# A change to a kernel

A Trainium2 kernel in raw Bass. Each change is traced through the code before it is run; then its result is given, and at the end why.

## The inputs

The reference program's inputs, by name, type and shape:

~~~text
x: float32 [8, 256, 144]
cond_1152: float32 [8, 144]
L0_cond_W_qkv: float32 [144, 432]
L0_cond_b_qkv: float32 [432]
L0_cond_W_proj: float32 [144, 144]
L0_cond_b_proj: float32 [144]
L0_cond_W_fc1: float32 [144, 576]
L0_cond_b_fc1: float32 [576]
L0_cond_W_fc2: float32 [576, 144]
L0_cond_b_fc2: float32 [144]
L0_cond_W_ada: float32 [144, 864]
L0_cond_b_ada: float32 [864]
L1_cond_P: float32 [144, 64]
L1_cond_W: float32 [2016, 144]
L1_cond_b: float32 [2016]
~~~

## The kernel

This version passes the check below. Parts that the changes do not touch are left out, as marked.

~~~python
from contextlib import ExitStack
import concourse.bass as bass
from concourse import mybir
F32 = mybir.dt.float32
BF16 = mybir.dt.bfloat16
ACT = mybir.ActivationFunctionType
ALU = mybir.AluOpType
AX = mybir.AxisListType
def cond_seq_program(nc, x, cond_t, w_qkv, w_rests, w_proj, w_fc1, w_fc2, w_ada, p_mat, p_t, w_rot, out):
    B, L, C = x.shape
    H = 16
    D = C // H
    FF = w_fc1.shape[1]
    R = p_mat.shape[1]
    NV = R * R
    VC = w_rot.shape[1]
    LT = L // 128
    NT = B * LT
    CB = C - 128
    QC = 96
    NQ = 2 * C // QC
    FC = FF // 128
    FL = FF - 128 * FC
    G = H // 4
    H2 = H // 2
    SR = 6 * CB + 3
    KS = 6 * D
    ATT_SCALE = float(D) ** -0.5
    ATT_EPS = 1e-6
    SQUARINGS = 14
# ... lines 31 to 37 stand in the diff
    PAIR_STEPS = 12
    ctx = ExitStack()
    with ctx:
        def sb(name, shape, dt=F32):
            return ctx.enter_context(nc.sbuf_tensor(name, shape, dt))
        def pb(name, shape, dt=F32):
            return ctx.enter_context(nc.psum_tensor(name, shape, dt))
        def sem(name):
            return ctx.enter_context(nc.semaphore(name))
        scr_ada = nc.dram_tensor("scr_ada", [B, 6 * C], F32, kind="Internal").ap()
        scr_v = nc.dram_tensor("scr_v", [B, R, R], F32, kind="Internal").ap()
        scr_qk = nc.dram_tensor("scr_qk", [3, 2 * C, L], BF16, kind="Internal").ap()
        ident = sb("ident", [128, 128])
        identb = sb("identb", [128, 128], BF16)
        half_i = sb("half_i", [2 * R, BP, R])
        below = sb("below", [R, R])
        onesb = sb("onesb", [3 * H2 * 2, L], BF16)
# ... lines 55 to 70 left out
        wrT_a = sb("wrT_a", [128, NV])
        late = sb("late", [128, NV])
        wrT_b = late[0:CB + 1, :]
# ... lines 74 to 82 left out
        msr = sb("msr", [128, B, 4, CB])
# ... lines 84 to 88 left out
        idle = sb("idle", [128, 512], BF16)
# ... lines 90 to 95 left out
        efs = wrT_a[0:R, B * C:B * C + B * R].rearrange("p (b n) -> p b n", b=B)
        fq = wrT_a[:, 0:B * C].rearrange("p (b n) -> p b n", b=B)
# ... lines 98 to 155 left out
        ps = [ps2[:, i, :] for i in range(2)]
# ... lines 157 to 161 left out
        up_bank = [pst[0][:, 0:2, :].rearrange("p a l -> p (a l)"), pst[0][:, 2:4, :].rearrange("p a l -> p (a l)"), ps[0], ps[1]]
        st_bank = [pst[0][:, 2 * i:2 * i + 2, :].rearrange("p a l -> p (a l)") for i in range(2)]
        S = {}
        def s(name):
            if name not in S:
                S[name] = sem(name)
            return S[name]
# ... lines 169 to 192 left out
        def chain_steps(t, n):
            at = PROLOGUE_STEPS + (t + 1) * NS + n
            return range(at, at + 1) if at < CHAIN else range(0)
        def mlp_steps(t, i):
            at = PROLOGUE_STEPS + (B + 1) * NS + PAIR_STEPS * t + i
            return range(at, at + 1) if at < CHAIN else range(0)
        BASIS_TURN = (R - PROLOGUE_STEPS) // NS - 1
# ... lines 200 to 233 left out
        def _(pe):
            mm = nc.tensor.matmul
            tr = nc.tensor.transpose
            def project(o, a, b, wa, wb):
                mm(o, a, wa, start=True, stop=False)
                return mm(o, b, wb, start=False, stop=True)
            def eliminate(k):
                pe.wait_ge(s("g_ready"), k + 1)
                mm(m4[0:R, 0:R + 1], ident[0:R, k:k + 1].to_broadcast([R, R]), gm[:, k:k + R + 1], start=True, stop=True).then_inc(s("g_row"), 1)
            def basis(i):
# ... lines 244 to 246 left out
                elif i == 1:
                    pe.wait_ge(s("linvT_ready"), 1)
                    mm(m4[0:R, 0:C], linvT[:, :], pT[:, :], start=True, stop=True).then_inc(s("qtu_filled"), 1)
# ... lines 250 to 253 left out
            def reflect(k):
                pe.wait_ge(s("sign_ready"), k + 1)
                mm(m4[0:R, 0:R - k], ident[0:R, k:k + 1].to_broadcast([R, R]), qst[:, k:R], start=True, stop=True).then_inc(s("pivot_row"), 1)
            def chain(steps):
                for i in steps:
                    if i < R - 1:
                        eliminate(i)
                    elif i < R - 1 + N_BASIS:
                        basis(i - (R - 1))
                    else:
                        reflect(i - (R - 1) - N_BASIS)
            def quarters(bank, a, b, cols, n, part):
                for i in range(4):
                    at = slice(cols + n * i, cols + n * i + n)
                    if part == 0:
                        last = mm(bank[32 * i:32 * i + 32, 0:n], siluT[:, 0, :], a[:, at], start=True, stop=False)
                    else:
                        last = mm(bank[32 * i:32 * i + 32, 0:n], siluT[0:CB + 1, 1, :], b[0:CB + 1, at], start=False, stop=True)
                return last
            def conditioning(part):
                if part == 0:
                    pe.wait_ge(s("wada_loaded"), 32)
                last = quarters(st_bank[0], wada_a, wada_b, 0, 6 * C // 4, part)
                if part:
                    last.then_inc(s("ada_filled"), 1)
            def modulation_columns(k):
                if k == 0:
                    pe.wait_ge(s("silu_ready"), 2)
                    pe.wait_ge(s("wada_first"), 32)
                silu_a, silu_b = siluT[:, 0, 0:B], siluT[0:CB + 1, 1, 0:B]
                for i in range(2):
                    at = C * (3 * k + i)
                    main = slice(4 * B * k + B * i, 4 * B * k + B * i + B)
                    last = project(st_bank[1][:, main], wada_a[:, at:at + 128], wada_b[:, at:at + 128], silu_a, silu_b)
                    if k == 0:
                        last = project(st_bank[1][0:CB, B * (2 + i):B * (3 + i)], wada_a[:, at + 128:at + C], wada_b[:, at + 128:at + C], silu_a, silu_b)
                last.then_inc(s("adaT_filled"), 1)
            def modulation_rests():
                pe.wait_ge(s("own_ready"), 4)
                mm(ps[0][:, :], ones[:, :], own[:, :, :, :].rearrange("a b i c -> a (b i c)"), start=True, stop=True).then_inc(s("msr_filled"), 1)
            def entries(i, bank):
                if i == 0:
                    pe.wait_ge(s("wr_loaded"), 16 * (NV // VC + 1))
                m = claim(pe, bank, "v", i)
                quarters(m, wrT_a, wrT_b, 2048 * i, 512, 0)
                filled(quarters(m, wrT_a, wrT_b, 2048 * i, 512, 1), "v", i)
# ... lines 300 to 305 left out
            def square_matrix(bank):
                pe.wait_ge(s("aa_ready"), 2)
                m = claim(pe, bank, "a2", 0)
                for p in range(BP):
                    for half in (slice(0, R), slice(R, 2 * R)):
                        last = mm(m[half, R * p:R * p + R], aa[half, p, 1, :], aa[half, p, 0, :], start=True, stop=True)
                filled(last, "a2", 0)
            def times_square(bank):
                pe.wait_ge(s("qq_ready"), 2)
                m = claim(pe, bank, "e0", 0)
                for p in range(BP):
                    for e in range(2):
                        for half in (slice(0, R), slice(R, 2 * R)):
                            at = (2 * p + e) * R
                            last = mm(m[half, at:at + R], a2[half, p, :], qq[half, p, e, :], start=True, stop=True)
                filled(last, "e0", 0)
            def square(n, bank):
                pe.wait_ge(s("ef_ready"), n + 1)
                m = claim(pe, bank, "square", n)
                for p in range(BP):
                    for e in range(2):
                        for half in (slice(0, R), slice(R, 2 * R)):
                            at = (2 * p + e) * R
                            last = mm(m[half, at:at + R], ef[half, p, 1 - e, :], ef[half, p, e, :], start=True, stop=True)
                filled(last, "square", n)
            def rotate_basis(i, bank):
                pe.wait_ge(s("efs_ready"), 2)
                m = claim(pe, bank, "fq", i)
                for j, b in enumerate(range(3 * i, min(3 * i + 3, B))):
                    for half in (slice(0, R), slice(R, 2 * R)):
                        last = mm(m[half, C * j:C * j + C], efs[:, b, :], qt[:, :], start=True, stop=True)
                filled(last, "fq", i)
            def transpose_h(n, bank):
                m = claim(pe, bank, "hT", n)
                pe.wait_ge(s("normed"), n + 1)
                for lt in range(LT):
                    last = tr(m[:, 128 * lt:128 * lt + 128], hb[:, n % 2, lt, 0:128], ident[:, :])
                if n < 1:
                    filled(last, "hT", n)
                    for lt in range(LT):
                        last = tr(ps[1][0:CB, 128 * lt:128 * lt + 128], hb[:, n % 2, lt, 128:C], ident[:, :])
                    last.then_inc(s("hTf_filled"), 1)
                    return
                if n == 1:
                    pe.wait_ge(s("identb_ready"), 1)
                pe.wait_ge(s("h_parts"), n)
                for lt in range(LT):
                    last = tr(m[0:SR, L + 64 * lt:L + 64 * lt + 64].bitcast(BF16), hr[:, n % 2, lt, :], identb[:, :])
                filled(last, "hT", n)
            def qk(name, chunks, b, bank, part=None):
                if part in (None, 0):
                    await_drain(pe, "hT", b)
                    claim(pe, bank, name, b)
                    if b < 1:
                        pe.wait_ge(s("hTf_ready"), 1)
                        pe.wait_ge(s("wqkv_loaded"), 32)
                m = shared[bank]
                for c in chunks:
                    cols = slice(QC * c, QC * c + QC)
                    if b < 1:
                        last = project(m[0:QC, (c % 2) * L:(c % 2) * L + L], wqkv_a[:, cols], wqkv_b[:, cols], hTa[:, 0, :], hTf)
                        continue
                    last = project(m[0:QC, (c % 2) * L:(c % 2) * L + L], wqkv_a[:, cols], wqkv_r[:, cols], hTa[:, b % 4, :], hTr[:, b % 4, :])
                if part in (None, 1):
                    filled(last, name, b)
            def values(b, bank):
                m = claim(pe, bank, "values", b)
                for lt in range(LT):
                    rows = slice(128 * lt, 128 * lt + 128)
                    if b < 1:
                        last = project(m[:, C * lt:C * lt + C], hTa[:, 0, rows], hTf[:, rows], wqkv_a[:, 2 * C:3 * C], wqkv_b[:, 2 * C:3 * C])
                        continue
                    last = project(m[:, C * lt:C * lt + C], hTa[:, b % 4, rows], hTr[:, b % 4, rows], wqkv_a[:, 2 * C:3 * C], wqkv_r[:, 2 * C:3 * C])
                filled(last, "values", b)
            def maxima(b, n):
# ... lines 381 to 383 left out
                u = NS * b + n
                if u:
                    pe.wait_ge(s("max_done"), u)
                for i in range(2):
                    for e in range(2):
                        ins = mm(ps[e][:, L * i:L * i + L], qs[64 * e:64 * e + KS, b % 3, 2 * g + i, 128 * lt:128 * lt + 128],
# ... lines 390 to 397 left out
            def scores(t, n):
                g, mt = divmod(n, LT)
                u = NS * t + n
                if n in (0, NS // 2):
                    pe.wait_ge(s("shift_loaded"), 64 * t + 32 * (n // (NS // 2) + 1))
                if u:
                    pe.wait_ge(s("exp_done"), u)
                for i in range(2):
                    for e in range(2):
                        last = mm(pst[0][:, 2 * e + i, :], ks[64 * e:64 * e + KS + 2, t % 3, 2 * g + i, 128 * mt:128 * mt + 128],
                                  qs[64 * e:64 * e + KS + 2, t % 3, 2 * g + i, :], start=True, stop=True)
                last.then_inc(s("scores_filled"), 1)
            def weighted(t, g, bank):
# ... lines 411 to 416 left out
                for mt in range(LT):
                    n = 2 * g + mt
                    pe.wait_ge(s("exp_done"), NS * t + n + 1)
                    columns = ve[:, t % 3, mt, :, :].rearrange("p h e -> p (h e)")
                    for j in range(4):
                        i, e = divmod(j, 2)
                        last = mm(m[32 * j:32 * j + 32, 0:L], columns[:, 32 * (4 * g + j) - 16 * second:][:, 0:32], pex[:, n % 4, 2 * e + i, :],
# ... lines 424 to 444 left out
            def projection(t, bank):
                await_drain(pe, "oc", t)
                m = claim(pe, bank, "proj", t)
                for lt in range(LT):
                    rows = slice(128 * lt, 128 * lt + 128)
                    last = project(m[:, C * lt:C * lt + C], oTa[:, rows], oTb[:, rows], wp[:, 0, :], wp[:, 1, :])
                filled(last, "proj", t)
            def turn_a(t):
                for n in range(NS):
                    if real(t + 1):
                        maxima(t + 1, n)
                    if t == 0 and n == 0:
                        pe.wait_ge(s("ada_copied"), 4)
                        pe.wait_ge(s("adaT_ready"), 3)
                    if real(t):
                        scores(t, n)
# ... lines 461 to 478 stand in the diff
                        if real(t):
                            shift(t, 1, 5)
                        if real(t - 1):
                            by_token(t - 1, 0, 6)
                        if t >= 0 and real(t + 2):
                            values(t + 2, 7)
                        if t == EXPM:
                            transpose_upper(5)
                    if n == 2:
                        if real(t - 1):
                            by_token(t - 1, 1, 5)
                        if real(t):
                            weighted(t, 0, 7)
                    if n == 3:
                        transpose_h(t + 3, 6)
                        if t == EXPM:
# ... lines 495 to 500 left out
                    if n == 5:
                        if real(t + 3):
                            qk("qk2", (2,), t + 3, 6)
                        if real(t + 1) and t >= 0:
                            shift(t + 1, 0, 5)
                        if t == EXPM:
                            times_square(5)
                    if n == 6:
                        if real(t):
                            weighted(t, 2, 7)
                        if real(t + 3):
                            qk("qk01", (0, 1), t + 3, 6)
                    if (t, n) in SQUARES:
                        square(SQUARES[t, n], 5)
                    if n == 7 and real(t - 1):
                        projection(t - 1, 6)
                    if (t, n) in ENTRIES:
                        entries(ENTRIES[t, n], 5)
# ... lines 519 to 524 stand in the diff
            pe.wait_ge(s("p_loaded"), 32)
            pe.wait_ge(s("gm_ready"), 2)
            mm(m4[0:R, 0:R], pa[:, :], pa[:, :], start=True, stop=False)
# ... lines 528 to 546 stand in the diff
                if t == 1:
                    pe.wait_ge(s("wp_loaded"), 16)
                turn_a(t)
            def up_projection(p, part):
                if part == 0:
                    for b in (2 * p, 2 * p + 1):
                        await_drain(pe, "hT", B + b)
                slots = slice(2 * (p % 2), 2 * (p % 2) + 2)
                chunks = range(2 * part, min(2 * part + 2, FC + 1))
                at = (FC + 1) * p + chunks[-1]
                if at >= 4:
                    pe.wait_ge(s("gelu_done"), at - 3)
                for h, w, first in ((hTa, wfc1_a, True), (hTr, wfc1_r, False)):
                    for c in chunks:
                        m = up_bank[((FC + 1) * p + c) % 4]
                        if c < FC:
                            last = mm(m, w[:, 128 * c:128 * c + 128], h[:, slots, :], start=first, stop=not first)
                            continue
                        for lt in range(LT):
                            last = mm(m[64 * lt:64 * lt + FL, 0:256], w[:, 128 * FC:FF], h[:, slots, 128 * lt:128 * lt + 128], start=first, stop=not first)
# ... lines 567 to 571 left out
            def down_projection(b, lt):
# ... lines 573 to 577 left out
                for c in range(FC + 1):
                    last = mm(m7[:, C * lt:C * lt + C], gT[b // 2 % 2][:, c, b % 2, 128 * lt:128 * lt + 128], wfc2[:, c + lt * (c == FC), :], start=(c == 0), stop=(c == FC))
                if lt == LT - 1:
                    filled(last, "fc2", b)
            def coordinates(b):
                await_drain(pe, "x2T", b)
                m = claim(pe, 6, "z", b)
                for lt in range(LT):
                    mm(m[R * lt:R * lt + R, 0:128], qa[:, :], x2Ta[:, 128 * lt:128 * lt + 128], start=True, stop=False)
                for lt in range(LT):
                    last = mm(m[R * lt:R * lt + R, 0:128], qb[:, :], x2Tb[:, 128 * lt:128 * lt + 128], start=False, stop=True)
                filled(last, "z", b)
            def rotation(p, banks):
                m = [claim(pe, banks[lt], f"w{lt}", p) for lt in range(LT)]
                for i in range(2):
                    for lt in range(LT):
                        half = slice(R * lt, R * lt + R)
                        ins = mm(m[lt][:, C * i:C * i + C], zT[half, 2 * p + i, :], fq[half, 2 * p + i, :], start=True, stop=True)
# ... lines 596 to 600 left out
            pe.wait_ge(s("exp_done"), NS * B)
            pe.wait_ge(s("max_done"), NS * B)
# ... lines 603 to 608 left out
            for u in range(PAIRS):
                more = u + 1 < PAIRS
                chain(mlp_steps(u, 0))
                if more:
                    up_projection(u + 1, 0)
                chain(mlp_steps(u, 1))
# ... lines 615 to 618 left out
                chain(mlp_steps(u, 2))
# ... lines 620 to 622 left out
                chain(mlp_steps(u, 3))
                if u:
                    coordinates(2 * u - 1)
                chain(mlp_steps(u, 4))
                down_projection(2 * u, 1)
                chain(mlp_steps(u, 5))
# ... lines 629 to 631 left out
                    transpose_h(B + 2 * u + 4, 5)
                chain(mlp_steps(u, 6))
                down_projection(2 * u + 1, 0)
                chain(mlp_steps(u, 7))
                x2_channels(2 * u)
                chain(mlp_steps(u, 8))
                down_projection(2 * u + 1, 1)
                chain(mlp_steps(u, 9))
                if more:
                    up_projection(u + 1, 2)
                if 2 * u + 5 < B:
                    transpose_h(B + 2 * u + 5, 5)
                chain(mlp_steps(u, 10))
                coordinates(2 * u)
                chain(mlp_steps(u, 11))
            chain(mlp_steps(PAIRS, 0))
# ... lines 648 to 654 stand in the diff
            pe.wait_ge(s("fq_ready"), 3)
            await_drain(pe, "z", B - 1)
            for p in range(BP):
                rotation(p, (5 + 2 * p % 3, 5 + (2 * p + 1) % 3))
        @block.vector
        def _(dve):
            steps = [0]
            def then(ins):
                steps[0] += 1
                ins.then_inc(s("dve_step"), 1)
                dve.wait_ge(s("dve_step"), steps[0])
            def eliminate(k):
                dve.wait_ge(s("g_row"), k + 1)
                then(nc.vector.reciprocal(gp[:, 0:1], m4[0:R, 0:1]))
                then(nc.vector.tensor_scalar(gp[:, 1:2], gm[:, k:k + 1], gp[:, 0:1], below[:, k:k + 1], ALU.mult, ALU.mult))
                nc.vector.scalar_tensor_tensor(out=gm[:, k + 1:k + R + 1], in0=m4[0:R, 1:R + 1], scalar=gp[:, 1:2], in1=gm[:, k + 1:k + R + 1],
# ... lines 671 to 704 left out
            def chain(steps):
                for i in steps:
                    if i < R - 1:
                        eliminate(i)
                    elif i < R - 1 + N_BASIS:
                        basis(i - (R - 1))
                    else:
                        reflect(i - (R - 1) - N_BASIS)
# ... lines 713 to 736 left out
            def modulation_columns(k):
                dve.wait_ge(s("adaT_filled"), k + 1)
                dve.wait_ge(s("one_more_ready"), 2)
                nc.vector.tensor_tensor(adaT[:, 2 * k:2 * k + 2, :].rearrange("p i b -> p (i b)"), st_bank[1][:, 4 * B * k:4 * B * k + 2 * B],
                                        one_more[:, 0:2, :].rearrange("p i b -> p (i b)"), ALU.add).then_inc(s("adaT_ready"), 1)
                if k == 0:
                    nc.vector.tensor_tensor(adaTr[:, :, :].rearrange("p i b -> p (i b)"), st_bank[1][0:CB, 2 * B:4 * B],
                                            one_more[0:CB, 0:2, :].rearrange("p i b -> p (i b)"), ALU.add).then_inc(s("adaT_ready"), 1)
            def last_channels():
# ... lines 746 to 748 left out
                nc.vector.tensor_scalar(hTf[0:CB, :], ps[1][0:CB, 0:L], adaTr[:, 1, 0:1], adaTr[:, 0, 0:1], ALU.mult, ALU.add).then_inc(s("hTf_ready"), 1)
            def rest_of(name, b, c0, n):
                m = await_fill(dve, name, b)
                dve.wait_ge(s("hi_ready"), 2 * b + (1 if name == "qk2" else 2))
# ... lines 753 to 759 left out
            def batch_rows():
                dve.wait_ge(s("ada_filled"), 1)
                for k in range(2):
                    for i in range(2):
                        at = C * (3 * k + i) + 128
                        quarter, col = divmod(at, 6 * C // 4)
                        rest = st_bank[0][32 * quarter:32 * quarter + B, col:col + CB]
                        nc.vector.scalar_tensor_tensor(out=own[:, :, 2 * k + i, :], in0=rest.unsqueeze(1).to_broadcast([B, B, CB]), scalar=float(i),
                                                       in1=ident[0:B, 0:B].unsqueeze(2).to_broadcast([B, B, CB]), op0=ALU.add, op1=ALU.mult).then_inc(s("own_ready"), 1)
            def statistics(tiles, name):
                for t in tiles:
                    ins = nc.vector.bn_stats(bst[:, t, :], xin[:, t, :])
                then(ins)
                for t in tiles:
                    ins = nc.vector.bn_aggr(mv[:, t, :], bst[:, t, :])
                ins.then_inc(s(name), 1)
# ... lines 776 to 828 left out
            def maximum(b, n):
                g, lt = divmod(n, LT)
                dve.wait_ge(s("max_filled"), NS * b + n + 1)
                if b and n % (NS // 2) == 0:
                    dve.wait_ge(s("shift_ready"), 2 * (b - 1) + n // (NS // 2) + 1)
                nc.vector.tensor_reduce(nm[:, lt, :, 2 * g:2 * g + 2], ps2[:, :, :].rearrange("p e (h l) -> p e h l", h=2),
                                        AX.X, ALU.max, negate=True).then_inc(s("max_done"), 1)
            def shift(b, hf):
                dve.wait_ge(s("max_done"), NS * b + 4 * hf + 4)
# ... lines 838 to 860 left out
            def mlp_statistics(b):
                dve.wait_ge(s("x1_ready"), b + 1)
                statistics(range(LT * b, LT * b + LT), "mv2_ready")
            def turn_a(t):
                for n in range(NS):
                    if real(t + 1):
                        maximum(t + 1, n)
                    chain(chain_steps(t, n))
# ... lines 869 to 871 left out
                        if real(t - 1):
                            by_token(t - 1, 0)
                        if t == EXPM:
                            generator()
                    if n == 2 and real(t - 1):
                        by_token(t - 1, 1)
                    if n == 3:
                        if t == -1:
                            shift(0, 0)
                        if t == EXPM:
                            polynomial()
                    if n == 4 and real(t - 2):
                        mlp_statistics(t - 2)
                    if n == 5 and t == EXPM:
                        exponential_of_scaled()
                    if (t, n) in SQUARES:
# ... lines 888 to 894 stand in the diff
            dve.wait_ge(s("gm_ready"), 2)
            dve.wait_ge(s("below_ready"), 2)
            silu_of_cond()
            dve.wait_ge(s("gram_filled"), 1)
            nc.vector.tensor_copy(gm[:, 0:R], m4[0:R, 0:R]).then_inc(s("g_ready"), 1)
# ... lines 900 to 925 stand in the diff
            gated("proj", B - 2, 0, res[:, :, :])
            for lt in range(LT):
                by_token(B - 1, lt)
            mlp_statistics(B - 2)
            for u in range(PAIRS):
                for i in range(PAIR_STEPS):
                    if i == 3 and u == 0:
                        gated("proj", B - 1, 0, res[:, :, :])
                    if i == 5:
                        gated("fc2", 2 * u, 1, res2[:, :, :])
                    if i == 6 and u == 0:
                        mlp_statistics(B - 1)
# ... lines 938 to 944 stand in the diff
            for i in range(3):
                rotated_basis(i)
            for p in range(BP):
                for lt in range(LT):
                    m = await_fill(dve, f"w{lt}", p)
                    xb = xin[:, 2 * LT * p:2 * LT * p + 2 * LT, :].rearrange("p (b t) c -> p b t c", t=LT)[:, :, lt, :]
                    drained(nc.vector.tensor_tensor(xb, m[:, 0:2 * C].rearrange("p (b c) -> p b c", b=2), xb, ALU.add), f"w{lt}", p)
        @block.scalar
        def _(act):
            xv = x.rearrange("b (p t) c -> p b t c", t=LT)
            act.dma_start(xin[:, 0:LT, :], xv[:, 0, :, :]).then_inc(s("x0_loaded"), 16)
            act.dma_start(pa[:, :], p_mat[0:128, :]).then_inc(s("p_loaded"), 16)
            act.dma_start(pbm[:, :], p_mat[128:C, :]).then_inc(s("p_loaded"), 16)
            act.wait_ge(s("cond_loaded"), 16)
            nc.scalar.activation(cexp[:, :], csb[:, :], ACT.Exp, scale=-1.0).then_inc(s("cexp_ready"), 1)
            act.dma_start(wrest[:, :], w_rests).then_inc(s("wrest_loaded"), 16)
            act.wait_ge(s("zero_ready"), 1)
            nc.scalar.copy(ve[:, :, :, :, :].rearrange("p s t h e -> p (s t h e)"), zero[:, :].to_broadcast([128, 3 * LT * H * 32])).then_inc(s("ve_zeroed"), 1)
            def ada_rows():
                act.wait_ge(s("ada_filled"), 1)
                for i in range(4):
                    n = 6 * C // 4
                    nc.scalar.copy(ada[:, n * i:n * i + n], st_bank[0][32 * i:32 * i + B, 0:n]).then_inc(s("ada_copied"), 1)
# ... lines 968 to 974 left out
            def evac_hT(n):
                m = await_fill(act, "hT", n)
                b, which = n % B, n // B
                if which == 0:
                    act.wait_ge(s("adaT_ready"), 2)
                elif n == B:
                    act.wait_ge(s("adaT_ready"), 3)
                if n == 2:
                    act.wait_ge(s("padded"), 5)
                if 4 <= n < B + 4:
                    await_fill(act, "values", n - 4)
                elif n >= B + 4:
                    act.wait_ge(s("fc1_filled"), 3 * ((n - B - 4) // 2 + 1))
                ins = nc.scalar.activation(hTa[:, n % 4, :], m[:, 0:L], ACT.Identity, bias=adaT[:, 2 * which, b:b + 1], scale=adaT[:, 2 * which + 1, b:b + 1])
                if n < 1:
                    drained(ins, "hT", n)
                    return
                drained(nc.scalar.copy(hTr[:, n % 4, :], m[0:SR, L:L + L // 2].bitcast(BF16)), "hT", n)
            def evac_qk(name, b, c0, n):
                m = await_fill(act, name, b)
                if b > 1:
                    act.wait_ge(s("rest_ready"), b - 1)
                else:
                    await_drain(act, "qk2", 0)
                    await_drain(act, "qk01", 0)
                act.wait_ge(s("part0_written"), 16 * b)
                both = m[0:QC, 0:n * L].rearrange("p (c l) -> p c l", c=n)
                nc.scalar.copy(qk32[:, c0:c0 + n, :], both).then_inc(s("qk_kept"), 1)
                drained(nc.scalar.copy(parts[:, 0, c0:c0 + n, :], both), name, b)
            def evac_values(b):
                m = await_fill(act, "values", b)
# ... lines 1006 to 1010 left out
                drained(ins, "values", b)
                await_drain(act, "values", b)
                act.sem_inc(s("values_used"), 1)
            def exp(t, n):
                u = NS * t + n
# ... lines 1016 to 1031 left out
                    act.wait_ge(s("shift_loaded"), 64 * (b - 1) + 32 * hf + 32)
                drained(nc.scalar.copy(nmT[:, hf, :], m[0:2 * H2, 0:L // 2].bitcast(BF16)), f"nmT{hf}", b)
                if b == 0:
                    await_drain(act, f"nmT{hf}", b)
                    if hf == 0:
                        act.wait_ge(s("ks_ones"), 32)
                    shift_rows(act, b, hf)
            def channels(t):
                m = await_fill(act, "oc", t)
                if t:
                    await_fill(act, "proj", t - 1)
                nc.scalar.copy(oTa[:, :], m[:, 0:L])
                drained(nc.scalar.copy(oTb[0:CB + 1, :], m[0:CB + 1, L:2 * L]), "oc", t)
            def turn_a(t):
                for n in range(NS):
                    if real(t):
# ... lines 1048 to 1066 stand in the diff
                        if real(t):
                            shift(t, 1)
                        if t >= 0 and real(t + 2):
                            evac_values(t + 2)
                    if n == 4 and real(t):
                        evac_oT(t, 0)
                    if n == 3:
                        evac_hT(t + 3)
                    if n == 4 and real(t - 1):
                        channels(t - 1)
                    if n == 5:
                        if real(t + 3):
                            evac_qk("qk2", t + 3, 2, 1)
                        if real(t + 1) and t >= 0:
                            shift(t + 1, 0)
                    if n == 6 and real(t + 3):
                        evac_qk("qk01", t + 3, 0, 2)
                    if (t, n) in ENTRIES:
                        v_kept(ENTRIES[t, n])
            evac_hT(0)
            high_part("qk2", 0, 2, 1)
# ... lines 1088 to 1097 stand in the diff
                act.wait_ge(s("fc1_filled"), 3 * p + part + 1)
                if p >= 2 and part == 0:
                    await_fill(act, "fc2", 2 * p - 3)
                for c in range(2 * part, min(2 * part + 2, FC + 1)):
                    m = up_bank[((FC + 1) * p + c) % 4]
                    if c < FC:
                        ins = nc.scalar.activation(gT[p % 2][:, c, :, :].rearrange("k b l -> k (b l)"), m, ACT.Gelu_apprx_tanh)
                    else:
                        for lt in range(LT):
                            half = slice(64 * lt, 64 * lt + FL)
                            ins = nc.scalar.activation(gT[p % 2][half, FC, :, 128 * lt:128 * lt + 128], m[half, 0:256].rearrange("k (b l) -> k b l", b=2), ACT.Gelu_apprx_tanh)
                    ins.then_inc(s("gelu_done"), 1)
            def x2_transposed(b):
                m = await_fill(act, "x2T", b)
                nc.scalar.copy(x2Ta[:, :], m[:, 0:L])
                drained(nc.scalar.copy(x2Tb[0:CB, :], m[0:CB, L:2 * L]), "x2T", b)
# ... lines 1114 to 1120 left out
            evac_hT(B + 3)
            for u in range(PAIRS):
# ... lines 1123 to 1132 left out
                if 2 * u + 4 < B:
                    evac_hT(B + 2 * u + 4)
# ... lines 1135 to 1137 left out
                if 2 * u + 5 < B:
                    evac_hT(B + 2 * u + 5)
# ... lines 1140 to 1143 left out
        def _(sp):
# ... lines 1145 to 1160 left out
            def parts_out(b):
# ... lines 1162 to 1165 left out
                else:
                    await_drain(sp, "qk01", b)
                    await_drain(sp, "qk2", b)
# ... lines 1169 to 1172 left out
            def stack(b):
                if b >= 3:
                    sp.wait_ge(s("scores_filled"), NS * (b - 3) + NS)
                for i in range(3):
                    if b == 0 and i == 0:
                        continue
                    sp.wait_ge(s(f"part{i}_written"), 16 * b + 16)
                    stack_after(sp, b, i)
                    if b and i == 2:
                        stack_rows(sp, b, 5, 0)
            def shift(b, hf):
                await_drain(sp, f"nmT{hf}", b)
                shift_rows(sp, b, hf)
            def entries_out():
                for i in range(2):
                    await_drain(sp, "v", i)
                for q in range(4):
                    sp.dma_start(scr_v.rearrange("b (h q i) j -> q b h (i j)", h=2, q=4)[q], vsb[32 * q:32 * q + B, :, :]).then_inc(s("v_written"), 16)
            def upper_rows():
                sp.wait_ge(s("v_written"), 64)
# ... lines 1193 to 1200 stand in the diff
                    stack(1)
                if t > 0:
                    shift(t, 1)
                if t >= 0 and real(t + 2):
                    stack(t + 2)
                if t == 0:
                    sp.dma_start(wp[:, :, :], w_proj.rearrange("(a p) n -> p a n", p=128)).then_inc(s("wp_loaded"), 16)
                    sp.dma_start(wfc2[:, :, :], w_fc2.rearrange("p (c n) -> p c n", n=C)).then_inc(s("mlp_loaded"), 16)
                    sp.dma_start(wfc1_a[:, :], w_fc1).then_inc(s("mlp_loaded"), 16)
                if t == 1:
                    entries_out()
                if t >= 0 and real(t + 1):
                    shift(t + 1, 0)
                if t == 1:
                    upper_rows()
                if t == -1:
                    sp.wait_ge(s("ada_copied"), 4)
# ... lines 1218 to 1231 left out
        def _(pool):
# ... lines 1233 to 1242 left out
            def weight_stack():
                cols = slice(3 * C, 3 * C + FF)
                w, high = wrest[:, cols], whigh[:, cols]
                pool.wait_ge(s("wrest_loaded"), 16)
                for i in range(2):
                    nc.gpsimd.tensor_copy(high, w).then_inc(s("wfc_ready"), 1)
                    pool.wait_ge(s("wfc_ready"), 3 * i + 1)
                    nc.gpsimd.tensor_scalar(wsum[:, :], high, masks[:, i:i + 1], None, ALU.mult).then_inc(s("wfc_ready"), 1)
                    pool.wait_ge(s("wfc_ready"), 3 * i + 2)
                    nc.gpsimd.tensor_tensor(wstack[:, cols] if i else w, wsum[:, :], w, ALU.add).then_inc(s("wfc_ready"), 1)
                    if i == 0:
                        pool.wait_ge(s("wfc_ready"), 3)
# ... lines 1255 to 1273 left out
            def last_parts(n):
                b, which, slot = n % B, n // B, n % 2
                def tiled(i):
                    return msr[:, b, 2 * which + i, :].unsqueeze(1).to_broadcast([128, LT, CB])
# ... lines 1278 to 1287 left out
            def split(b):
                await_drain(pool, "qk01", b)
                await_drain(pool, "qk2", b)
# ... lines 1291 to 1301 left out
            def shift(b, hf):
                pool.wait_ge(s("max_done"), NS * b + 4 * hf + 4)
# ... lines 1304 to 1334 left out
            pool.wait_ge(s("mv_ready"), 1)
# ... lines 1336 to 1339 left out
            nc.gpsimd.memset(hr[:, :, :, 6 * CB:SR], 1.0).then_inc(s("ones_ready"), 1)
            pool.wait_ge(s("ve_zeroed"), 1)
            nc.gpsimd.memset(ve[:, :, :, :, D:D + 1], 1.0).then_inc(s("ve_zeroed"), 1)
            nc.gpsimd.tensor_copy(identb[:, :], ident[:, :]).then_inc(s("identb_ready"), 1)
            nc.gpsimd.memset(half_i[:, :, :], 0.0).then_inc(s("half_ready"), 1)
            for i in range(2):
                pool.wait_ge(s("half_ready"), i + 1)
                nc.gpsimd.affine_select(out=half_i[:, :, :], in_=half_i[:, :, :], compare_op=ALU.not_equal, fill=0.5, base=-R * i,
                                        pattern=[[0, BP], [-1, R]], channel_multiplier=1).then_inc(s("half_ready"), 1)
            for pad in (oTb, x2Tb, qb):
                nc.gpsimd.memset(pad[:, :], 0.0).then_inc(s("padded"), 1)
            pool.wait_ge(s("padded"), 3)
            for lt in range(LT):
                half = slice(64 - 64 * lt, 128 - 64 * lt)
                nc.gpsimd.memset(gT[0][half, FC, :, 128 * lt:128 * lt + 128], 1.0).then_inc(s("padded"), 1)
                pool.wait_ge(s("padded"), 4 + lt)
# ... lines 1356 to 1362 stand in the diff
            deviations(slice(4, 8))
            normalise(2)
            last_parts(2)
            split(1)
            pool.wait_ge(s("mv_ready"), 5)
            deviations(slice(8, NT))
            for t in range(-1, B):
                if t > 0:
                    shift(t, 1)
                if t >= 0:
                    normalise(t + 3)
                    last_parts(t + 3)
                if real(t - 2):
                    added("proj", t - 2, res[:, :, :], "x1_ready")
                if t >= 0 and real(t + 1):
                    shift(t + 1, 0)
                if t == BASIS_TURN:
# ... lines 1380 to 1385 stand in the diff
            for lt in range(LT):
                half = slice(64 - 64 * lt, 128 - 64 * lt)
                nc.gpsimd.memset(gT[1][half, FC, :, 128 * lt:128 * lt + 128], 1.0).then_inc(s("gT1_ones"), 1)
                pool.wait_ge(s("gT1_ones"), lt + 1)
            normalise(B + 3)
            last_parts(B + 3)
            added("proj", B - 2, res[:, :, :], "x1_ready")
            mlp_deviations(B - 2)
            normalise(B + 4)
            last_parts(B + 4)
            added("proj", B - 1, res[:, :, :], "x1_ready")
            mlp_deviations(B - 1)
            normalise(B + 5)
            last_parts(B + 5)
            for b in range(B):
                added("fc2", b, res2[:, :, :], "x2_ready")
# ... lines 1402 to 1405 left out
def _laid_out(inputs, np):
    C, H, D, R = 144, 16, 9, 64
    f = {k: np.asarray(v, np.float32) for k, v in inputs.items()}
    rows = lambda w, b: np.concatenate([f[w], f[b][None, :]], 0)
    w_qkv = rows('L0_cond_W_qkv', 'L0_cond_b_qkv')
    by_dimension = [k * C + (2 * h + e) * D + d for k in range(2) for d in range(D) for e in range(2) for h in range(H // 2)]
    w_qkv = w_qkv[:, by_dimension + list(range(2 * C, 3 * C))]
    w_fc1 = rows('L0_cond_W_fc1', 'L0_cond_b_fc1')
    both = np.concatenate([w_qkv, w_fc1], 1)[128:]
    part = np.array([i for i in (0, 1, 2, 0, 1, 0) for _ in range(16)] + [0, 1, 2])
# ... lines 1416 to 1420 left out
    w_proj = np.concatenate([rows('L0_cond_W_proj', 'L0_cond_b_proj'), np.zeros((256 - C - 1, C), np.float32)], 0)
# ... lines 1422 to 1426 left out
    w_rot = np.zeros((C + 1, R, R), np.float32)
    iu, ju = np.triu_indices(R, k=1)
    w_rot[0:C, iu, ju] = f['L1_cond_W'].T
    w_rot[C, iu, ju] = f['L1_cond_b']
    p = f['L1_cond_P']
    return [('x', f['x']), ('cond_t', cond_t), ('w_qkv', w_qkv), ('w_rests', w_rests), ('w_proj', w_proj),
            ('w_fc1', w_fc1[0:128]), ('w_fc2', w_fc2.reshape(128, 6 * C)), ('w_ada', rows('L0_cond_W_ada', 'L0_cond_b_ada')),
            ('p', p), ('p_t', p.T), ('w_rot', w_rot.reshape(C + 1, 8, 512).transpose(1, 0, 2).reshape(8 * (C + 1), 512))]
# ... lines 1435 to 1451 left out
~~~

## The check

Each version is built for the chip and then run in the instruction-level simulator with its race detector on. The run must end, and the outputs must be finite and agree with the reference within bounds. A version can fail by a data race, a semaphore race, a deadlock, NaN or inf, wrong values, a read of memory that it has not written, or a refusal by the build. The simulator fills memory that was never written with NaN and refuses most reads of bytes that still belong to an earlier tile.

## Change 1, to the kernel above

~~~diff
--- before.py
+++ after.py
@@ -31,7 +31,7 @@
     BP = B // 2
     NS = 2 * G
     ROWS = [(0, 0), (0, 1), (1, 1), (1, 0), (0, 2), (2, 0)]
-    PROLOGUE_STEPS = 9
+    PROLOGUE_STEPS = 6
     N_BASIS = 6
     CHAIN = (R - 1) + N_BASIS + R
     PAIRS = B // 2
@@ -461,18 +461,14 @@
                     chain(chain_steps(t, n))
                     if t == -1:
                         if n == 0:
-                            transpose_h(1, 6)
-                        if n == 1:
                             pe.wait_ge(s("wstack_ready"), 4)
                             qk("qk2", (2,), 1, 6)
+                        if n == 1:
+                            qk("qk01", (0, 1), 1, 5)
                         if n == 2:
-                            qk("qk01", (0, 1), 1, 5)
-                        if n == 3:
                             values(1, 7)
                         if n == 4:
                             shift(0, 0, 5)
-                        if n == 7:
-                            modulation_columns(1)
                     if n == 0 and real(t - 1):
                         weighted(t - 1, G - 1, 7)
                     if n == 1:
@@ -519,6 +515,10 @@
             def without_reader(n):
                 for _ in range(n):
                     mm(m7[:, :], idle[:, 0:128], idle[:, :], start=True, stop=True)
+            def without_reader_in_scores(n):
+                pe.wait_ge(s("ada_copied"), 4)
+                for _ in range(n):
+                    mm(st_bank[0][:, :], idle[:, 0:128], idle[:, :], start=True, stop=True)
             pe.wait_ge(s("idle_ready"), 1)
             without_reader(8)
             pe.wait_ge(s("ident_ready"), 2)
@@ -528,19 +528,26 @@
             mm(m4[0:R, 0:R], pbm[:, :], pbm[:, :], start=False, stop=True).then_inc(s("gram_filled"), 1)
             modulation_columns(0)
             transpose_h(0, 6)
-            chain(range(0, 1))
+            without_reader(4)
             qk("qk2", (2,), 0, 7)
             qk("qk01", (0,), 0, 5, 0)
-            chain(range(1, 2))
+            chain(range(0, 1))
             qk("qk01", (1,), 0, 5, 1)
             conditioning(0)
             conditioning(1)
+            chain(range(1, 2))
+            modulation_columns(1)
+            without_reader_in_scores(4)
+            modulation_rests()
             chain(range(2, 3))
+            values(0, 7)
             chain(range(3, 4))
-            modulation_rests()
+            transpose_h(1, 6)
+            without_reader_in_scores(3)
             chain(range(4, 5))
-            values(0, 7)
-            chain(range(5, 9))
+            without_reader_in_scores(3)
+            chain(range(5, 6))
+            without_reader_in_scores(3)
             pe.wait_ge(s("ones_ready"), 4)
             pe.wait_ge(s("msr_ready"), 1)
             for t in range(-1, B):
@@ -648,7 +655,7 @@
             x2_channels(B - 1)
             chain(mlp_steps(PAIRS, 1))
             coordinates(B - 1)
-            for i in range(2, 4):
+            for i in range(2, 7):
                 chain(mlp_steps(PAIRS, i))
             for i in range(3):
                 rotate_basis(i, 5 + i)
@@ -888,7 +895,6 @@
                         squared(SQUARES[t, n])
                     if n == 7 and t == -1:
                         shift(0, 1)
-                        modulation_columns(1)
             nc.vector.memset(idle[:, :], 0.0).then_inc(s("idle_ready"), 1)
             dve.wait_ge(s("x0_loaded"), 16)
             statistics(range(0, 2), "mv_ready")
@@ -900,26 +906,24 @@
             dve.wait_ge(s("g_ready"), 1)
             normalised()
             modulation_columns(0)
-            chain(range(0, 1))
             last_channels()
             dve.wait_ge(s("x1_loaded"), 16)
             statistics(range(2, 4), "mv_ready")
             rest_of("qk2", 0, 2, 1)
             stack_of_weights()
-            chain(range(1, 2))
+            chain(range(0, 1))
             rest_of("qk01", 0, 0, 2)
             split(0)
             batch_rows()
+            chain(range(1, 2))
+            modulation_columns(1)
+            dve.wait_ge(s("msr_filled"), 1)
+            nc.vector.tensor_copy(msr[:, :, :, :].rearrange("p b i c -> p (b i c)"), ps[0][:, :]).then_inc(s("msr_ready"), 1)
             chain(range(2, 3))
             dve.wait_ge(s("x2_loaded"), 16)
-            statistics(range(4, 8), "mv_ready")
-            chain(range(3, 4))
-            dve.wait_ge(s("msr_filled"), 1)
-            nc.vector.tensor_copy(msr[:, :, :, :].rearrange("p b i c -> p (b i c)"), ps[0][:, :]).then_inc(s("msr_ready"), 1)
-            for k in range(2):
-                chain(range(4 + k, 5 + k))
-                statistics(range(8 + 4 * k, 12 + 4 * k), "mv_ready")
-            chain(range(6, 9))
+            for k in range(3):
+                statistics(range(4 + 4 * k, 8 + 4 * k), "mv_ready")
+                chain(range(3 + k, 4 + k))
             dve.wait_ge(s("pt_loaded"), 16)
             for t in range(-1, B):
                 turn_a(t)
@@ -938,7 +942,7 @@
                     if i == 10:
                         gated("fc2", 2 * u + 1, 1, res2[:, :, :])
                     chain(mlp_steps(u, i))
-            for i in range(4):
+            for i in range(7):
                 chain(mlp_steps(PAIRS, i))
             signs()
             signed_exponential()
@@ -1048,19 +1052,13 @@
                         exp(t, n)
                     if t == -1:
                         if n == 0:
-                            evac_hT(1)
+                            evac_qk("qk2", 1, 2, 1)
                         if n == 1:
-                            evac_qk("qk2", 1, 2, 1)
+                            evac_qk("qk01", 1, 0, 2)
                         if n == 2:
-                            evac_qk("qk01", 1, 0, 2)
-                        if n == 3:
                             evac_values(1)
-                            act.dma_start(wrT_b.rearrange("p (c n) -> p c n", n=VC), w_rot.rearrange("(c p) n -> p c n", p=C + 1)[128:C + 1]).then_inc(s("wr_loaded"), 16)
                         if n == 4:
                             shift(0, 0)
-                    rows = NS * t + n + 5
-                    if 0 <= rows < NV // VC:
-                        act.dma_start(wrT_a[:, VC * rows:VC * rows + VC], w_rot[(C + 1) * rows:(C + 1) * rows + 128, :]).then_inc(s("wr_loaded"), 16)
                     if n == 0 and real(t - 1):
                         evac_oT(t - 1, 1)
                     if n == 1:
@@ -1088,10 +1086,12 @@
             high_part("qk01", 0, 0, 2)
             act.wait_ge(s("part0_written"), 16)
             stack_after(act, 0, 0)
+            act.wait_ge(s("own_ready"), 4)
+            ada_rows()
             act.wait_ge(s("part2_written"), 16)
             stack_rows(act, 0, 5, 0)
             evac_values(0)
-            ada_rows()
+            evac_hT(1)
             for t in range(-1, B):
                 turn_a(t)
             def gelu(p, part):
@@ -1193,8 +1193,14 @@
                 for i in range(2):
                     rows = slice(R // 2 * i, R // 2 * i + R // 2)
                     sp.dma_start(up[rows, :, :], scr_v.rearrange("b i j -> i b j")[rows]).then_inc(s("up_loaded"), 16)
+            def rotation_weights(pieces):
+                for i in pieces:
+                    sp.dma_start(wrT_a[:, VC * i:VC * i + VC], w_rot[(C + 1) * i:(C + 1) * i + 128, :]).then_inc(s("wr_loaded"), 16)
+            rotation_weights(range(0, 4))
             parts_out(0)
             stack(0)
+            rotation_weights(range(4, NV // VC))
+            sp.dma_start(wrT_b.rearrange("p (c n) -> p c n", n=VC), w_rot.rearrange("(c p) n -> p c n", p=C + 1)[128:C + 1]).then_inc(s("wr_loaded"), 16)
             for t in range(-1, B):
                 if t == -1:
                     parts_out(1)
@@ -1356,7 +1362,6 @@
             pool.wait_ge(s("mv_ready"), 2)
             deviations(slice(2, 4))
             normalise(1)
-            weight_stack()
             pool.wait_ge(s("msr_ready"), 1)
             last_parts(1)
             pool.wait_ge(s("mv_ready"), 3)
@@ -1380,6 +1385,8 @@
                     basis_norms()
                 if real(t - 2):
                     mlp_deviations(t - 2)
+                if t == 0:
+                    weight_stack()
                 if real(t + 3):
                     split(t + 3)
             await_fill(pool, "oT1", B - 1)
~~~

### Trace

1. The diff, in order.
- `PROLOGUE_STEPS` 9 to 6: moves every chain step from 6 on, and with it `BASIS_TURN`.
- PE turn -1: `transpose_h(1, 6)` and `modulation_columns(1)` leave; qk2, qk01 and values of batch 1 move one step earlier (banks 6, 5, 7).
- New `without_reader_in_scores`, writing `st_bank[0]` after `ada_copied` 4.
- PE prologue: reordered, with filler matmuls in `m7` and `st_bank[0]`; `values(0, 7)` moves and `transpose_h(1, 6)` joins.
- PE and DVE tails: steps to 6 instead of 3.
- DVE prologue: chain steps, `modulation_columns(1)`, the `msr` copy and statistics reordered.
- ACT: `evac_hT(1)` and `ada_rows()` moved, with an `own_ready` wait; `wrT_a` and `wrT_b` loads removed.
- SP: those loads added.
- Pool: `weight_stack()` moves from the prologue to turn 0.

2. Chain count. R=64, so CHAIN = 63+6+64 = 133. B=8 and NS=8: the prologue takes 0..5, the turns take 6 + 9*8 = 78 steps in all, and four pairs of 12 bring it to 126. The tail has 126..132, so `i` is 0..6. PE runs 0, 1, then `range(2, 7)`; DVE runs `range(7)`. Both run every step exactly once. In the prologue PE issues 0, 1, 2, 3, 4, 5 and DVE issues 0, 1, 2, then `3 + k` for k=0..2. The counts agree.

3. Can the prologue deadlock? DVE needs qk2(0) before step 0. PE issues qk2 and qk01 chunk 0 before `eliminate(0)`, needing only `hTf_ready`, which `last_channels()` gives earlier on DVE. PE qk01 part 1 and `conditioning` then need nothing from later DVE work. DVE `batch_rows` gets `ada_filled`, then step 1, whose PE side follows `conditioning(1)`. `modulation_columns(1)` fills `adaT_filled` to 2 after step 1 on PE, and DVE waits for it after step 1. PE then waits `ada_copied` 4: ACT gets there after `part0_written` 16 and `own_ready` 4. The first rests on qk01(0), already issued; the second on `batch_rows`. PE `modulation_rests`, then DVE `msr_filled`, then step 2 on both. No cycle appears.

4. Does filler in `st_bank[0]` collide with readers? In the prologue its readers are DVE `batch_rows` and ACT `ada_rows`. `act.wait_ge(s("own_ready"), 4)` stands before `ada_rows()`, so `ada_copied` 4 implies that the four DVE reads ended. The Trainium skill's PSUM page says that any two engines in one bank and quadrant collide, reads included; the new wait also separates DVE from ACT. DVE reads `st_bank[1]` for `modulation_columns(1)`, a different 2 KiB bank. The later `scores` writes are PE, in order.

5. `modulation_columns(1)` writes `st_bank[1]` columns 32..47. Could DVE still be reading columns 0..31 of that bank? PE already waited `hTf_ready` in qk(0), and `last_channels` consumes `adaTr`, the last output of `modulation_columns(0)`. `wada_loaded` 32 was awaited in `conditioning(0)`. `adaT_ready` goes 2 to 3, from DVE only; the wait for 3 at turn 0 stays. Closed.

6. `without_reader(4)` writes `m7` before `qk("qk2", (2,), 0, 7)`. No other engine has read bank 7 yet, and both are PE writes in order; qk2 opens with `start=True`.

7. `transpose_h(1, 6)` now precedes `pe.wait_ge(s("ones_ready"), 4)` and reads all of `hr[:, 1, lt, :]`, including the ones columns. Is their write ordered? Pool issues `memset(hr[:, :, :, 6 * CB:SR], 1.0)` before the `identb` copy and before `last_parts(1)`. PE waits `identb_ready` 1 and `h_parts` 1. The skill's GPSIMD page warns that cores drift apart, but an instruction completes only when all eight cores signal, and each core takes instructions in turn. A completed `identb` copy over 128 partitions thus puts every core past the memset.

8. Does `transpose_h(1)` get its inputs? Pool: `mv_ready` 2, `normalise(1)`, `msr_ready` 1, `last_parts(1)`. DVE supplies `msr_ready` before step 2; PE reaches the transpose after step 3. ACT reads it in `evac_hT(1)` after `evac_values(0)`, which PE filled earlier. Turn -1 then matches on both sides: qk2 at 0, qk01 at 1, values at 2, hT 2 at 3, shift at 4.

9. Statistics: 0:2, 2:4, then 4:8, 8:12, 12:16 make `mv_ready` 5, the largest count Pool waits for. `x2_loaded` still precedes 4:8.

10. Rotation loads. `wr_loaded` must reach 16*9 = 144: four pieces, four pieces, one `wrT_b`. PE waits for the full total, so DMA completion order is immaterial. SP now issues the first four with no printed wait. The printed views in `wrT_a` are `efs` and `fq`, both used after the entries. `late` may share bytes with other tensors in lines 74 to 82, which are left out; no printed line puts an early tensor there.

11. `weight_stack` at turn 0. It waits `wrest_loaded`, and its `wfc_ready` counts start from zero as before, reaching 6. Its columns begin at 3*C, apart from the qkv columns of `stack_of_weights`. Its products are used in `up_projection`, after all turns. The consuming wait and any aliasing of `wsum` or `whigh` are in omitted lines.

12. `BASIS_TURN`: (64-6)//8-1 = 6, before it was 5. Basis 0 is step 63 = 6+56+1, turn 6 n=1; basis 1 is n=2, basis 2 is n=3. Pool reaches `basis_norms()` only after `shift(7, 0)`, which needs `max_done` 60, from `maximum(7, 3)` at turn 6 n=3. Does DVE wait for the norms before that? In basis 0 or 1 it would be a cycle. In basis 2 it would not, since `maximum` precedes `chain` within n=3, and PE issues `maxima(7, 3)` before its own step. Printed PE code makes the unnormalised product in basis 1 (`qtu_filled`), and the formula uses R, the step number of basis 1, which fits a Pool job fed by basis 1 and read from basis 2 on. The deciding DVE and Pool lines are left out, so this stays a risk, with no failure shown.

13. Weighing. Counts, bank ownership and prologue waits close. The riskiest new access is the PE write to `st_bank[0]`, closed by `act.wait_ge(s("own_ready"), 4)` together with `ada_copied` 4. A deadlock at the basis step would rank first among failures, and aliasing of the early loads next; neither is shown by a printed line. The forecast is a pass.

Verdict before the run: it passes the check (chance of passing: 66 in 100).

### Result

The version passed the check.

## Why change 1 passed

A near version failed with a data race:

~~~text
PsumBankConflict: PSUM bank conflict (core 0): DVE READ(pst0) and the earlier Activation READ(pst0) both use PSUM bank 2, partitions 0-31, and nothing orders them: the earlier instruction is Activation instruction #10 and engine DVE is only synchronized with Activation instructions through #9.
Prior Instruction I-4055 : ACT TensorCopy wait:S[ada_filled]>=1 out=[dt.float32@ada_set:[[864, 8], [1, 216]]] in=[dt.float32@pst0_set:[[1024, 8], [1, 216]]]  update:S[ada_copied]++1
[cut]
~~~

From that version to this one:

~~~diff
--- before.py
+++ after.py
@@ -1085,7 +1085,8 @@
             high_part("qk2", 0, 2, 1)
             high_part("qk01", 0, 0, 2)
-            ada_rows()
             act.wait_ge(s("part0_written"), 16)
             stack_after(act, 0, 0)
+            act.wait_ge(s("own_ready"), 4)
+            ada_rows()
             act.wait_ge(s("part2_written"), 16)
             stack_rows(act, 0, 5, 0)
~~~

The easiest place to break is `st_bank[0]`, which lies in `pst[0]`. `conditioning(1)` raises `ada_filled`, and two engines then read the bank: DVE in `batch_rows()` and ACT in `ada_rows()`. Both wait only for `ada_filled` 1, so that semaphore orders neither after the other.

In the near version `ada_rows()` ran without waiting for DVE. The message names `DVE READ(pst0)` and `Activation READ(pst0)`, bank 2, partitions 0-31, and says that nothing orders them. I-4055 waits `S[ada_filled]>=1` and updates `S[ada_copied]`, which makes it a copy of `ada_rows()`. The DVE instruction is cut off; it is likely the first read of `batch_rows()`.

Here `act.wait_ge(s("own_ready"), 4)` stands first. Each of the four DVE reads raises `own_ready` by 1, so all four have ended. PE filler in the same bank waits `ada_copied` 4 and thus follows both readers.

The old kernel had no such wait beside `ada_rows()`. It was protected because ACT ran `evac_values(0)` first, and PE issued `values(0, 7)` only after `modulation_rests()` had waited `own_ready` 4.

The deciding rule, in the message and on the Trainium skill's PSUM page, is that two engines may not use one bank and quadrant at once, reads included.

The trace in hindsight. The forecast was right. Step 4 decided it: it named both readers of `st_bank[0]` in the prologue, the new wait, and the `ada_copied` wait that holds back the PE filler.

Step 3 is false in "needing only `hTf_ready`": `qk` for batch 0 also waits for the drain of "hT" 0 and for `wqkv_loaded` 32. Neither needs a chain step in the printed code, so its conclusion stands. Step 2 gives 78 as what the turns take; the nine turns take 72, and 78 is the total with the six prologue steps. Its later counts are right.

Steps 10, 11 and 12 left doubts that rested on omitted lines: bytes shared with `late`, the scratch of `weight_stack()`, and where DVE waits for `basis_norms()`. Step 12 also guessed from the formula of `BASIS_TURN`. The run ended without a race or deadlock, which settles these doubts for the simulator only; a chip was not run.

To carry over. To carry over: when a PSUM read moves ahead of waits that ordered it indirectly, list every other engine that reads or writes that bank and quadrant, and find what orders each pair; a shared wait on the fill does not order two readers.
